# A change to a kernel

A Trainium2 kernel in raw Bass for eight cores. Each change is traced through the code before it is run; then its result is given, and at the end why.

## The inputs

From the reference program:

~~~python
kernel_name = 'mk_seq_preln_d1_jaxref_1024_f5beac'
def setup_inputs(seed: int = 0):
    np.random.seed(seed)
    _w = jnp.asarray
    def _L0_attn_setup():
        import jax, jax.numpy as jnp
        import numpy as np
        HEADS = 16
        key = jax.random.key(seed)
        k0, k1, k2, k3 = jax.random.split(key, 4)
        B, S, E, D = (4, 2048, 1024, 64)
        return {'x': jax.random.normal(k0, (B, S, E), dtype=jnp.float32), 'Wq': jax.random.normal(k1, (E, D), dtype=jnp.float32) * E ** (-0.5), 'Wk': jax.random.normal(k2, (E, D), dtype=jnp.float32) * E ** (-0.5), 'Wv': jax.random.normal(k3, (E, D), dtype=jnp.float32) * E ** (-0.5)}
    _L0_attn_in = _L0_attn_setup()
    def _L0_ffn_setup():
        import jax, jax.numpy as jnp
        import numpy as np
        DIM = 1024
        def _reference_tuple_inner(x, W_r, W_k, W_v, mu_r, mu_k):
            B, T, C = x.shape
            x_prev = jnp.concatenate([jnp.zeros((B, 1, C), x.dtype), x[:, :-1, :]], axis=1)
            xr = mu_r * x + (1.0 - mu_r) * x_prev
            xk = mu_k * x + (1.0 - mu_k) * x_prev
            r = jax.nn.sigmoid(jnp.einsum('btc,dc->btd', xr, W_r))
            k = jnp.einsum('btc,dc->btd', xk, W_k)
            k_act = jnp.square(jax.nn.relu(k))
            out = r * jnp.einsum('btc,dc->btd', k_act, W_v)
            new_state = x[:, -1, :]
            return (out, new_state)
        key = jax.random.key(seed)
        ks = jax.random.split(key, 6)
        B, T, C = (8, 2048, DIM)
        x = jax.random.normal(ks[0], (B, T, C), dtype=jnp.float32)
        s = 1.0 / np.sqrt(C)
        W_r = jax.random.uniform(ks[1], (C, C), jnp.float32, -s, s)
        W_k = jax.random.uniform(ks[2], (C, C), jnp.float32, -s, s)
        W_v = jax.random.uniform(ks[3], (C, C), jnp.float32, -s, s)
        mu_r = jax.random.uniform(ks[4], (C,), jnp.float32)
        mu_k = jax.random.uniform(ks[5], (C,), jnp.float32)
        return {'x': x, 'W_r': W_r, 'W_k': W_k, 'W_v': W_v, 'mu_r': mu_r, 'mu_k': mu_k}
    _L0_ffn_in = _L0_ffn_setup()
    _d = {
        "L0_attn_x": _L0_attn_in["x"],
        "L0_attn_Wq": _L0_attn_in["Wq"],
        "L0_attn_Wk": _L0_attn_in["Wk"],
        "L0_attn_Wv": _L0_attn_in["Wv"],
        "L0_ffn_W_r": _L0_ffn_in["W_r"],
        "L0_ffn_W_k": _L0_ffn_in["W_k"],
        "L0_ffn_W_v": _L0_ffn_in["W_v"],
        "L0_ffn_mu_r": _L0_ffn_in["mu_r"],
        "L0_ffn_mu_k": _L0_ffn_in["mu_k"],
    }
    _x0 = _d["L0_attn_x"]
    _d["L0_attn_x"] = jax.random.normal(jax.random.fold_in(jax.random.key(seed), 1), (4, 4096, 1024), dtype=_x0.dtype)
    del _x0
    return _d
~~~

## The kernel

This version passes the check below. Parts that the changes do not touch are left out, as marked.

~~~python
import numpy as np
from contextlib import ExitStack
import concourse.bass as bass
import concourse.mybir as mybir
from concourse.bass_utils import run_bass_kernel_spmd
F32 = mybir.dt.float32
BF16 = mybir.dt.bfloat16
AF = mybir.ActivationFunctionType
ALU = mybir.AluOpType
AX = mybir.AxisListType
S = 4096
C = 1024
D = 64
CT = 8
KT = 32
TT = 32
# ... lines 17 to 26 stand in the diff
LN2OUT = list(range(16))
_PROGRAM_CACHE = {}
def unit_order():
    groups = [[], [], [], [], [], [], [], []]
    for kt in range(4):
        for n in range(4):
            groups[n].append((kt, 512 * n, 512))
    for kt in range(4, 8):
        groups[1].append((kt, 0, 1024))
    for kt in range(8, 12):
        groups[2].append((kt, 0, 1024))
    for kt in range(4, 12):
        groups[3].append((kt, 1024, 1024))
    for kt in range(12, 16):
        for i0 in (0, 1024):
            groups[3].append((kt, i0, 1024))
    for kt in range(16, 20):
        for i0 in (0, 1024):
            groups[4].append((kt, i0, 1024))
    for kt in range(16):
        groups[5].append((kt, 2048, 1024))
    for kt in range(16):
        groups[7].append((kt, 3072, 1024))
    for kt in range(16, 20):
        for i0 in (2048, 3072):
            groups[7].append((kt, i0, 1024))
    for kt in range(20, 32):
        for i0 in (0, 1024, 2048, 3072):
            groups[7].append((kt, i0, 1024))
# ... lines 56 to 71 stand in the diff
    NU = len(units)
    g_first = {}
    pieces = {}
# ... lines 75 to 96 left out
    for u in range(NB, NU):
        ready = [k for k in range(KT) if k not in out_pos and last_unit[k] + 4 <= u]
# ... lines 99 to 102 left out
    for kt in range(KT):
        if kt not in out_pos:
            out_pos[kt] = len(out_pos)
    out_seq = sorted(out_pos, key=out_pos.get)
# ... lines 107 to 122 stand in the diff
        sp = e(nc.sbuf_tensor("sp", [128, TOWN], F32))
        nmean2 = e(nc.sbuf_tensor("nmean2", [128, TOWN], F32))
        vpe2 = e(nc.sbuf_tensor("vpe2", [128, TOWN], F32))
        rstd2 = e(nc.sbuf_tensor("rstd2", [128, TOWN], F32))
        nmr2 = e(nc.sbuf_tensor("nmr2", [128, TOWN], F32))
        negm = e(nc.sbuf_tensor("negm", [128, KT], F32))
        ellp = e(nc.sbuf_tensor("ellp", [128, KT * 8], F32))
        ell = e(nc.sbuf_tensor("ell", [128, KT], F32))
        rell = e(nc.sbuf_tensor("rell", [128, KT], F32))
        hx = e(nc.sbuf_tensor("hx", [128, 16], F32))
# ... lines 133 to 148 stand in the diff
        P0, = opens(p0_cm)
# ... lines 150 to 181 stand in the diff
                  nc.sbuf_tensor("tmp", [128, C], F32),
                  nc.sbuf_tensor("out_tok", [128, TOWN, D], F32),
                  nc.sbuf_tensor("rl", [128, 2, 1024], BF16)]
        dxk, rr, ka, tmp, out_tok, rl = [e(cm) for cm in r2b_cm]
        w8 = tmp[:, 0:512].rearrange("p (a d) -> p a d", d=D)
        od8 = tmp[:, 512:1024].rearrange("p (a d) -> p a d", d=D)
        F = [e(nc.psum_tensor(f"F{i}", [128, 1024], F32)) for i in range(2)]
# ... lines 189 to 194 stand in the diff
        closes(tb_cm)
# ... lines 196 to 209 stand in the diff
        D_WV2 = sem("D_WV2")
# ... lines 211 to 231 stand in the diff
        A_EXP = sem("A_EXP")
        V_VS = sem("V_VS")
        P_O = sem("P_O")
# ... lines 235 to 237 left out
        V_ST2 = sem("V_ST2")
# ... lines 239 to 257 left out
        P_H = sem("P_H")
        V_H = sem("V_H")
        G_H = sem("G_H")
# ... lines 261 to 269 stand in the diff
        LN2GRP = [(3, 8), (8, 16), (0, 3)]
        ln2_grp = lambda t_: 0 if 3 <= t_ < 8 else 1 if t_ >= 8 else 2
# ... lines 272 to 277 left out
        FSEQ = []
        for q in range(4):
            FSEQ += [(kind, q, i) for kind in "RKV" for i in range(4)]
        f_at = {p: i for i, p in enumerate(FSEQ)}
        f_unit = lambda *p: F[f_at[p] % 3]
# ... lines 283 to 318 stand in the diff
                             in_=x_in[t_ * 128:(t_ + 1) * 128, :]).then_inc(D_R[t_], 16)
            for s in range(NP2, 5):
                c0 = 16 + 128 * (LN2SEQ[s] % 8)
                sy.wait_ge(A_Z1, s + 1)
                sy.dma_start_transpose(out=z1T[:, :, c0:c0 + 128],
                                       in_=z1[:, s % 2, :]).then_inc(D_T2[s % 2], 16)
            for q in range(4):
                if q < 3:
                    for j in range(4):
# ... lines 328 to 334 left out
                        if q >= 1:
                            sy.wait_ge(V_XK, xk_n(q - 1))
# ... lines 337 to 340 left out
                for j in range(4):
                    t_ = 4 * FBLK[q] + j
                    for h, cs in enumerate(LASTCS if 4 * q + j == 15 else [slice(0, C)]):
                        sy.wait_ge(V_Y, 4 * q + j + 1 + h)
                        sy.dma_start(out=y_out[t_ * 128:(t_ + 1) * 128, cs],
                                     in_=x1[:, t_, cs]).then_inc(D_Y, 16)
# ... lines 347 to 392 stand in the diff
                g.wait_ge(D_R[t_], 16)
                n = 4 * t_
                g.tensor_tensor(fold[:, 0:512], x1[:, t_, 0:512], x1[:, t_, 512:1024],
                                ALU.add).then_inc(G_XF, 1)
                g.wait_ge(G_XF, n + 1)
                g.tensor_tensor(fold[:, 512:768], fold[:, 0:256], fold[:, 256:512],
                                ALU.add).then_inc(G_XF, 1)
                g.wait_ge(G_XF, n + 2)
                g.tensor_tensor(fold[:, 768:896], fold[:, 512:640], fold[:, 640:768],
                                ALU.add).then_inc(G_XF, 1)
# ... lines 403 to 411 left out
            for i in (1, 2):
                a, b = LN2GRP[i]
                g.wait_ge(V_ST2, 7 * i + 6)
# ... lines 415 to 421 left out
            g.wait_ge(V_H, 7)
            g.tensor_tensor(hs[:, 4:5], hs[:, 3:4], mhalf[:, 0:1], ALU.pow).then_inc(G_H, 1)
# ... lines 424 to 540 stand in the diff
                             axis=AX.X).then_inc(V_VS, 1)
                v.wait_ge(V_VS, 3 * kt + 1)
                v.reciprocal(rell[:, kt:kt + 1], ell[:, kt:kt + 1]).then_inc(V_VS, 1)
                v.wait_ge(V_VS, 3 * kt + 2)
                v.tensor_scalar(vs[:, kt * D:(kt + 1) * D], vkt(kt),
                                rell[:, kt:kt + 1], None, ALU.mult).then_inc(V_VS, 1)
# ... lines 547 to 554 left out
            def ln2_stats(i):
# ... lines 556 to 561 left out
                if i:
                    v.wait_ge(V_ST2, n)
                v.scalar_tensor_tensor(w, xf[:, a:b, :], 0.125, o,
                                       ALU.mult, ALU.add).then_inc(V_ST2, 1)
                v.wait_ge(V_ST2, n + 1)
                v.scalar_tensor_tensor(od, bass.AP(so, a, [[TOWN, 128], [1, b - a], [0, D]]),
                                       -1.0 / D, o, ALU.mult, ALU.add).then_inc(V_ST2, 1)
                v.wait_ge(V_ST2, n + 3)
                v.tensor_tensor(w, w, od, ALU.mult).then_inc(V_ST2, 1)
                v.wait_ge(V_ST2, n + 4)
                v.reduce_sum(sp[:, a:b], w, axis=AX.X).then_inc(V_ST2, 1)
# ... lines 573 to 580 stand in the diff
                    v.wait_ge(A_SD, 1)
                    v.reciprocal(rstd2[:, a:b], vpe2[:, a:b]).then_inc(R_ST2, 1)
                v.wait_ge(V_ST2, 7 * i + 7)
                v.wait_ge(R_ST2, i + 1)
                v.tensor_tensor(nmr2[:, a:b], nmean2[:, a:b], rstd2[:, a:b],
                                ALU.mult).then_inc(V_NM, 1)
            def mix_d(c0, w, o, q, n_d):
                v.tensor_tensor(dxk[:, q % 2, :, o:o + w], z1T[:, :, c0:c0 + w],
                                z1T[:, :, c0 - 1:c0 + w - 1], ALU.subtract).then_inc(V_D, 1)
                v.wait_ge(V_D, n_d)
            def mix_r(c0, w, o, q):
                for ct in range(CT):
                    ins = v.scalar_tensor_tensor(
# ... lines 594 to 597 left out
            def mix_k(q):
                c0 = c_blk(q)
                v.wait_ge(V_XR, xr_n(q, 3))
                for ct in range(CT):
                    ins = v.scalar_tensor_tensor(
# ... lines 603 to 661 left out
            for q in range(4):
# ... lines 663 to 717 left out
                    mix_half(q + 1, 1)
                for j in range(0 if q else 3, 4):
# ... lines 720 to 801 stand in the diff
                t.matmul(f[:, 0:512], qk2[0:64, kt * 128:(kt + 1) * 128],
                         qk1[0:64, i0:i0 + 512], start=True, stop=True,
                         skip_group_check=True, tile_position=(0, 0)).then_inc(P_S, 1)
                if w == 1024:
                    t.matmul(f[:, 512:1024], qk1[64:128, kt * 128:(kt + 1) * 128],
                             qk2[64:128, i0 + 512:i0 + 1024], start=True, stop=True,
                             skip_group_check=True, tile_position=(64, 0)).then_inc(P_S, 1)
            def out_mm(kt):
                t.wait_ge(V_VS, 3 * kt + 3)
                for i, t_ in enumerate(LN2OUT):
                    ins = t.matmul(acc[:, t_, :], own_p(kt)[:, t_ * 128:(t_ + 1) * 128],
                                   vs[:, kt * D:(kt + 1) * D],
                                   start=(kt == out_seq[0] and i % 8 == 0), stop=(kt == KT - 1),
                                   skip_group_check=True)
# ... lines 816 to 913 stand in the diff
                    out_mm(out_after[u_])
            for kt in out_seq[len(out_after):]:
                out_mm(kt)
            t.wait_ge(A_EXP, NU)
            for kt in range(KT):
                for h in range(2):
                    ins = t.matmul(F[0][64 * h:64 * h + 64, 0:1],
# ... lines 921 to 923 left out
                                   skip_group_check=True,
                                   tile_position=(0, 64 * h))
                    if kt == KT - 1:
                        ins.then_inc(P_H, 1)
            def T2(s, n, to):
                t.wait_ge(A_Z1, n)
                for ct in range(CT):
                    src = (z1k[:, ct * 128:(ct + 1) * 128] if s == 0
                           else z1[:, s % 2, ct * 128:(ct + 1) * 128])
                    ins = t.transpose(to[:, ct, :], src, ident)
                ins.then_inc(P_T2, 1)
            def f_free(*p):
                if f_at[p] >= 3:
                    kind, q, i = FSEQ[f_at[p] - 3]
# ... lines 938 to 943 left out
            def R(q, j):
# ... lines 945 to 951 left out
                for ct in range(CT):
                    if q == 0 and j == 0:
                        t.wait_ge(V_XR, ct + 1)
                    for hh in range(2):
                        ins = t.matmul(f[:, hh * 512:(hh + 1) * 512],
# ... lines 957 to 979 left out
            def V(q, j):
# ... lines 981 to 984 left out
                if 4 * q + j == 15:
                    for cs in LASTCS:
                        for dt in range(CT):
                            ins = t.matmul(last_f(cs), ka[:, dt, j * 128:(j + 1) * 128],
# ... lines 989 to 993 left out
                for i in range(16):
# ... lines 995 to 997 left out
                    ins = t.matmul(f[:, hh * 512:(hh + 1) * 512],
# ... lines 999 to 1001 left out
                                   skip_group_check=True)
                ins.then_inc(P_F, 1)
            def warm(n):
                for i in range(n):
                    t.matmul(F[1][:, 0:512], ident, qk2[:, 0:512], start=True, stop=True,
                             skip_group_check=True)
# ... lines 1008 to 1015 left out
            for q in range(4):
# ... lines 1017 to 1022 left out
                if q == 0:
                    t.wait_ge(V_C, 2)
                    t.wait_ge(V_H, 3)
                    t.matmul(tf[1][:, 0:16], onesf[:, :], hx[:, :], start=True, stop=True,
                             skip_group_check=True).then_inc(P_H, 1)
        @block.scalar
# ... lines 1029 to 1038 stand in the diff
                    sc.wait_ge(V_MX, g_first[u_] + 1)
                if i0 == 0 and kt >= 20:
                    sc.wait_ge(P_O, out_pos[kt - 4] + 1)
                if i0 < 2048:
                    dst = own_p(kt)[:, i0:i0 + w]
                elif i0 == 2048:
                    dst = junk[:, u_ % 3, :]
                else:
                    dst = junkL[:, u_ % 3, 31 - kt:31 - kt + 1024]
                sc.wait_ge(P_S, ps_after[u_])
# ... lines 1049 to 1065 stand in the diff
            sc.activation(out_tok[:, 3:8, :], acc[:, 3:8, :], AF.Copy).then_inc(A_TOK, 1)
            sc.wait_ge(P_O, KT + 1)
            sc.activation(out_tok[:, 8:16, :], acc[:, 8:16, :], AF.Copy).then_inc(A_TOK, 1)
            sc.activation(out_tok[:, 0:3, :], acc[:, 0:3, :], AF.Copy).then_inc(A_TOK, 1)
            def ln2_apply(s):
# ... lines 1071 to 1079 left out
                sc.activation(z1k[:, :] if s == 0 else z1[:, s % 2, :], x1[:, t_, :],
                              AF.Identity,
                              bias=nmr2[:, t_:t_ + 1],
                              scale=rstd2[:, t_:t_ + 1]).then_inc(A_Z1, 1)
# ... lines 1084 to 1137 left out
def kernel(L0_attn_x, L0_attn_Wq, L0_attn_Wk, L0_attn_Wv,
           L0_ffn_W_r, L0_ffn_W_k, L0_ffn_W_v, L0_ffn_mu_r, L0_ffn_mu_k):
    x = np.ascontiguousarray(np.asarray(L0_attn_x, dtype=np.float32))
    Wq = np.asarray(L0_attn_Wq, dtype=np.float32)
    Wk = np.asarray(L0_attn_Wk, dtype=np.float32)
    Wv = np.asarray(L0_attn_Wv, dtype=np.float32)
    Wr = np.asarray(L0_ffn_W_r, dtype=np.float32)
    Wkf = np.asarray(L0_ffn_W_k, dtype=np.float32)
    Wvf = np.asarray(L0_ffn_W_v, dtype=np.float32)
    mur = np.asarray(L0_ffn_mu_r, dtype=np.float32)
    muk = np.asarray(L0_ffn_mu_k, dtype=np.float32)
# ... lines 1149 to 1161 stand in the diff
    in_maps = []
    for c in range(8):
# ... lines 1164 to 1178 stand in the diff
    for c in range(8):
        b, h = c // 2, c % 2
        y[b, h * 2048:(h + 1) * 2048] = np.asarray(res.results[c]["y_out"])
    return y
~~~

## The check

Each version is built for the chip and then run in the instruction-level simulator with its race detector on. The run must end, and the outputs must be finite and agree with the reference within bounds. A version can fail by a data race, a semaphore race, a deadlock, NaN or inf, wrong values, a read of memory that it has not written, or a refusal by the build. The simulator fills memory that was never written with NaN and refuses most reads of bytes that still belong to an earlier tile. The race detector takes semaphore waits and drains, with what follows from them, as order. Queue order serves between TensorE's matmuls and transposes, except in the row-tile case below; on another engine it does not order a compute instruction's write after an earlier compute instruction's read, whatever the distance. It also counts as data races, when nothing orders them, two engines on one PSUM bank and 32-partition quadrant, reads included; two matmuls from different row tiles of one tiling mode into one bank and quadrant; and two Pool instructions in which different Q7 cores both read or both write the same 16 partitions, the cores being counted from each operand's start partition. A wait on an engine's compute instruction covers its earlier compute instructions. Most reads of SBUF or PSUM bytes last written under another tensor's name are refused, padding included.

## Change 1, to the kernel above

~~~diff
--- before.py
+++ after.py
@@ -17,10 +17,8 @@
 TOWN = 16
 EPS = 1e-5
 RC = 1.0 / C
-NPT = 16
-NA = 12
-NSC = 4
-NF2 = 20
+NX = [1, 1, 1, 1, 2, 2, 4, 4, 4, 4, 4, 4]
+NF2 = 48
 NB = 64
 FBLK = [1, 2, 3, 0]
 LN2SEQ = [3] + list(range(4, 16)) + [0, 1, 2]
@@ -56,16 +54,16 @@
     return groups
 def build_program():
     nc = bass.Bass("TRN2", target_bir_lowering=False)
-    x_in = nc.dram_tensor("x_in", [S, C], F32, kind="ExternalInput").ap()
-    wqk_in = nc.dram_tensor("wqk_in", [128, 8 * 128], F32, kind="ExternalInput").ap()
-    wv_in = nc.dram_tensor("wv_in", [128, 8 * D], F32, kind="ExternalInput").ap()
+    x_in = nc.dram_tensor("x_in", [2048, C], F32, kind="ExternalInput").ap()
+    xt_in = nc.dram_tensor("xt_in", [TT, 128, C], F32, kind="ExternalInput").ap()
+    wqkv_in = nc.dram_tensor("wqkv_in", [128, CT * 192], F32, kind="ExternalInput").ap()
     wr_in = nc.dram_tensor("wr_in", [128, 8 * C], F32, kind="ExternalInput").ap()
     wk_in = nc.dram_tensor("wk_in", [128, 8 * C], F32, kind="ExternalInput").ap()
     wv2_in = nc.dram_tensor("wv2_in", [128, 8 * C], F32, kind="ExternalInput").ap()
     mu_in = nc.dram_tensor("mu_in", [128, 16], F32, kind="ExternalInput").ap()
     xh_in = nc.dram_tensor("xh_in", [128, 8], F32, kind="ExternalInput").ap()
     hmask_in = nc.dram_tensor("hmask_in", [128, 1], F32, kind="ExternalInput").ap()
-    idsw_in = nc.dram_tensor("idsw_in", [128, 256], F32, kind="ExternalInput").ap()
+    id_in = nc.dram_tensor("id_in", [128, 128], F32, kind="ExternalInput").ap()
     y_out = nc.dram_tensor("y_out", [2048, C], F32, kind="ExternalOutput").ap()
     groups = unit_order()
     units = [u for g in groups for u in g]
@@ -107,16 +105,20 @@
     ctx = ExitStack()
     e = ctx.enter_context
     with ctx:
-        idsw = e(nc.sbuf_tensor("idsw", [128, 256], BF16))
+        identf = e(nc.sbuf_tensor("identf", [128, 128], F32))
+        identb = e(nc.sbuf_tensor("identb", [128, 128], BF16))
+        identc = e(nc.sbuf_tensor("identc", [128, 128], BF16))
+        onesb = e(nc.sbuf_tensor("onesb", [128, 128], BF16))
+        wmean = e(nc.sbuf_tensor("wmean", [128, 192], F32))
+        gj = e(nc.sbuf_tensor("gj", [128, 2, 128], BF16))
         mu = e(nc.sbuf_tensor("mu", [128, 16], F32))
         hmask = e(nc.sbuf_tensor("hmask", [128, 1], F32))
         xh = e(nc.sbuf_tensor("xh", [128, 8], F32))
         onesf = e(nc.sbuf_tensor("onesf", [128, 128], F32))
         mhalf = e(nc.sbuf_tensor("mhalf", [128, 2], F32))
         dumb = e(nc.sbuf_tensor("dumb", [128, 4], F32))
-        bnst = e(nc.sbuf_tensor("bnst", [128, 4, 12], F32))
-        ag = e(nc.sbuf_tensor("ag", [128, TT, 2], F32))
         nmean = e(nc.sbuf_tensor("nmean", [128, TT], F32))
+        ssq = e(nc.sbuf_tensor("ssq", [128, TT], F32))
         vpe = e(nc.sbuf_tensor("vpe", [128, TT], F32))
         rstd = e(nc.sbuf_tensor("rstd", [128, TT], F32))
         so = e(nc.sbuf_tensor("so", [128, TOWN], F32))
@@ -133,16 +135,18 @@
         hs = e(nc.sbuf_tensor("hs", [128, 8], F32))
         hz = e(nc.sbuf_tensor("hz", [128, 8], F32))
         junkL = e(nc.sbuf_tensor("junkL", [128, 3, 1024 + KT], BF16))
-        vs = e(nc.sbuf_tensor("vs", [128, KT * D], BF16))
         def opens(cms):
             return [cm.__enter__() for cm in cms]
         def closes(cms):
             for cm in reversed(cms):
                 cm.__exit__(None, None, None)
-        wqk_cm = [nc.sbuf_tensor("wqk", [128, 8, 128], BF16),
-                  nc.sbuf_tensor("wv", [128, 8, D], BF16)]
-        wqk, wv = opens(wqk_cm)
-        closes(wqk_cm)
+        wc_cm = [nc.sbuf_tensor("wqkvc", [128, CT, 194], BF16)]
+        wqkvc, = opens(wc_cm)
+        closes(wc_cm)
+        vs = e(nc.sbuf_tensor("vs", [128, KT * D], BF16))
+        w_cm = [nc.sbuf_tensor("wqkv", [128, CT, 192], BF16)]
+        wqkv, = opens(w_cm)
+        closes(w_cm)
         xf_cm = [nc.sbuf_tensor("xf", [128, TOWN, D], F32)]
         xf, = [e(cm) for cm in xf_cm]
         p0_cm = [nc.sbuf_tensor("P0", [128, 16, 2048], BF16)]
@@ -150,32 +154,29 @@
         closes(p0_cm)
         x1_cm = [nc.sbuf_tensor("x1", [128, TOWN, C], F32)]
         x1, = [e(cm) for cm in x1_cm]
-        r1a_cm = [nc.sbuf_tensor("xst", [128, 8, C], F32),
-                  nc.sbuf_tensor("zst", [128, 8, C], BF16),
-                  nc.sbuf_tensor("zT", [128, 2, 8, 1024], BF16)]
-        xst, zst, zT = opens(r1a_cm)
+        r1a_cm = [nc.sbuf_tensor("xT", [128, TT, CT, 128], BF16)]
+        xT, = opens(r1a_cm)
         closes(r1a_cm)
         r1b_cm = [nc.sbuf_tensor("wr", [128, 8, C], BF16),
                   nc.sbuf_tensor("wk", [128, 8, C], BF16),
                   nc.sbuf_tensor("wv2", [128, 8, C], BF16),
                   nc.sbuf_tensor("z1T", [128, 8, 1040], BF16)]
         wr, wk, wv2, z1T = [e(cm) for cm in r1b_cm]
-        fold_cm = [nc.sbuf_tensor("fold", [128, 896], F32)]
-        fold, = opens(fold_cm)
+        fold_cm = [nc.sbuf_tensor("fold", [128, 896], F32),
+                   nc.sbuf_tensor("qkv", [128, KT, 192], BF16)]
+        fold, qkv = opens(fold_cm)
         closes(fold_cm)
         r1c_cm = [nc.sbuf_tensor("xr", [128, 8, 512], BF16),
                   nc.sbuf_tensor("z1", [128, 2, C], BF16),
                   nc.sbuf_tensor("z1k", [128, C], BF16),
                   nc.sbuf_tensor("fill1", [128, 448], F32)]
         xr, z1, z1k, _f1 = [e(cm) for cm in r1c_cm]
-        r2a_cm = [nc.sbuf_tensor("qk1", [128, S], BF16),
-                  nc.sbuf_tensor("qk2", [128, S], BF16),
+        r2a_cm = [nc.sbuf_tensor("qk", [128, 2, S], BF16),
                   nc.sbuf_tensor("Prot", [128, 4, 2048], BF16),
-                  nc.sbuf_tensor("junk", [128, 3, 1024], BF16),
-                  nc.sbuf_tensor("vT", [128, 2, 512], BF16),
-                  nc.sbuf_tensor("v_sb", [128, 4, 2, 4, D], BF16)]
-        qk1, qk2, Prot, junk, vT, v_sb = opens(r2a_cm)
+                  nc.sbuf_tensor("junk", [128, 3, 1024], BF16)]
+        qk, Prot, junk = opens(r2a_cm)
         closes(r2a_cm)
+        qk1, qk2 = qk[:, 0, :], qk[:, 1, :]
         r2b_cm = [nc.sbuf_tensor("dxk", [128, 2, 8, 512], BF16),
                   nc.sbuf_tensor("rr", [128, 4, C], BF16),
                   nc.sbuf_tensor("ka", [128, 8, 512], BF16),
@@ -189,6 +190,12 @@
         tx_cm = [nc.psum_tensor(f"tx{i}", [128, 8, 128], BF16) for i in range(2)]
         tx = opens(tx_cm)
         closes(tx_cm)
+        pj_cm = [nc.psum_tensor(f"pj{i}", [128, 512], F32) for i in range(4)]
+        pj = opens(pj_cm)
+        closes(pj_cm)
+        mt_cm = [nc.psum_tensor(f"mt{i}", [128, 2, 512], BF16) for i in range(4)]
+        mt = opens(mt_cm)
+        closes(mt_cm)
         F.append(e(nc.psum_tensor("F2", [128, 1024], F32)))
         tb_cm = [nc.psum_tensor(f"tb{i}", [128, 8, 128], BF16) for i in range(2)]
         tb = opens(tb_cm)
@@ -196,14 +203,14 @@
         tf_cm = [nc.psum_tensor(f"tf{i}", [128, 512], F32) for i in range(2)]
         tf = opens(tf_cm)
         closes(tf_cm)
+        mxp = pj[3]
+        mxt = mt[3][:, :, 0:256]
         acc = e(nc.psum_tensor("acc", [128, TOWN, D], F32))
         sem = lambda name: e(nc.semaphore(name))
         D_ID = sem("D_ID")
-        D_WQK = sem("D_WQK")
-        D_WV = sem("D_WV")
+        D_W = sem("D_W")
         D_C = sem("D_C")
-        D_X = [sem(f"D_X{s}") for s in range(8)]
-        D_ZT = [sem(f"D_ZT{s}") for s in range(8)]
+        D_XT = [sem(f"D_XT{s}") for s in range(len(NX))]
         D_R = [sem(f"D_R{t}") for t in range(TOWN)]
         D_WR = sem("D_WR")
         D_WK = sem("D_WK")
@@ -211,21 +218,14 @@
         D_T2 = [sem(f"D_T2{i}") for i in range(2)]
         D_Y = sem("D_Y")
         V_C = sem("V_C")
+        P_CS = sem("P_CS")
+        V_W = sem("V_W")
+        P_PR = sem("P_PR")
         V_ST = sem("V_ST")
-        V_SC = sem("V_SC")
         G_ST = sem("G_ST")
-        G_Z = sem("G_Z")
+        V_E = sem("V_E")
         P_T = sem("P_T")
-        A_T = sem("A_T")
         V_T = sem("V_T")
-        P_QK = sem("P_QK")
-        V_QK = sem("V_QK")
-        P_SW = sem("P_SW")
-        V_SW = sem("V_SW")
-        P_V = sem("P_V")
-        V_V = sem("V_V")
-        P_VT = sem("P_VT")
-        V_VT = sem("V_VT")
         P_MX = sem("P_MX")
         V_MX = sem("V_MX")
         P_S = sem("P_S")
@@ -261,9 +261,10 @@
         block = e(nc.Block())
         def own_p(kt):
             return P0[:, kt, :] if kt < 16 else Prot[:, kt % 4, :]
-        zt_n = lambda i: 16 * ((i - NPT) // 8 + 1)
+        xt_of = [n for n, w in enumerate(NX) for _ in range(w)]
+        xt_at = [sum(NX[:n]) for n in range(len(NX))]
         def vkt(kt):
-            return v_sb[:, kt // 8, (kt // 4) % 2, kt % 4, :]
+            return qkv[:, kt, 128:192]
         c_blk = lambda q: 16 + 512 * (FBLK[q] % 2)
         xr_n = lambda q, j: 8 + j if q == 0 else 2 * q + 10 + j // 2
         xk_n = lambda q: 8 + q
@@ -283,36 +284,10 @@
         t2_n = lambda s: 16 * ((s - NP2) // 2 + 1)
         @block.sync
         def _(sy):
-            def load_x(i):
-                if i >= 8:
-                    sy.wait_ge(G_Z, i - 7)
-                sy.dma_start(out=xst[:, i % 8, :],
-                             in_=x_in[i * 128:(i + 1) * 128, :]).then_inc(D_X[i % 8], 16)
-            def turn_z(i):
-                sc = i // 8
-                sy.wait_ge(G_Z, i + 1)
-                if i % 8 == 0:
-                    sy.wait_ge(P_QK, 2 * (sc - 2) + 2)
-                    sy.wait_ge(P_V, 2 * (sc - 2) + 2)
-                sy.dma_start_transpose(
-                    out=zT[:, sc % 2, :, (i % 8) * 128:(i % 8 + 1) * 128],
-                    in_=zst[:, i % 8, :]).then_inc(D_ZT[i % 8], 16)
-            for i in range(24):
-                load_x(i)
-            for i in range(16, 20, 2):
-                turn_z(i)
-                turn_z(i + 1)
-                load_x(i + 8)
-                load_x(i + 9)
-            for i in range(20, 24):
-                turn_z(i)
-            for i in range(28, TT):
-                load_x(i)
+            sy.dma_start(out=identf[:, :], in_=id_in).then_inc(D_ID, 16)
             sy.dma_start(out=mu[:, :], in_=mu_in).then_inc(D_C, 16)
             sy.dma_start(out=hmask[:, :], in_=hmask_in).then_inc(D_C, 16)
             sy.dma_start(out=xh[:, :], in_=xh_in).then_inc(D_C, 16)
-            for i in range(24, TT):
-                turn_z(i)
             for t_ in range(TOWN):
                 sy.wait_ge(P_O, out_pos[t_] + 1)
                 sy.dma_start(out=x1[:, t_, :],
@@ -347,46 +322,18 @@
             sy.wait_ge(D_Y, 16 * (TOWN + 2))
         @block.gpsimd
         def _(g):
-            g.dma_start(out=idsw[:, :], in_=idsw_in).then_inc(D_ID, 16)
-            g.wait_ge(D_X[1], 16)
-            g.dma_start(out=wqk[:, :, :].rearrange("p a b -> p (a b)"),
-                        in_=wqk_in).then_inc(D_WQK, 16)
-            g.wait_ge(V_C, 2)
-            def scale(h):
-                sl = slice(2 * h, 2 * h + 2)
-                if h < NSC:
-                    n = h
-                    g.wait_ge(V_SC, 2 * h + 2)
-                else:
-                    n = NSC + 3 * (h - NSC) + 2
-                    g.wait_ge(V_ST, 6 * h + 6)
-                    g.tensor_scalar(nmean[:, sl], ag[:, sl, 0], -1.0, None,
-                                    ALU.mult).then_inc(G_ST, 1)
-                    g.tensor_scalar(vpe[:, sl], ag[:, sl, 1], EPS, None,
-                                    ALU.add).then_inc(G_ST, 1)
-                    g.wait_ge(G_ST, n)
-                g.tensor_tensor(rstd[:, sl], vpe[:, sl],
-                                bass.AP(mhalf, 0, [[2, 128], [0, 2]]),
+            g.dma_start(out=wqkv[:, :, :].rearrange("p a b -> p (a b)"),
+                        in_=wqkv_in).then_inc(D_W, 16)
+            for n, w in enumerate(NX):
+                i = xt_at[n]
+                g.dma_start(out=xT[:, i:i + w, :, :].rearrange("p n a b -> p n (a b)"),
+                            in_=xt_in[i:i + w].rearrange("n p c -> p n c")).then_inc(D_XT[n], 16)
+            g.wait_ge(V_C, 1)
+            for i in range(TT):
+                g.wait_ge(V_ST, 3 * i + 3)
+                g.tensor_tensor(rstd[:, i:i + 1], vpe[:, i:i + 1], mhalf[:, 0:1],
                                 ALU.pow).then_inc(G_ST, 1)
-                g.wait_ge(G_ST, n + 1)
-            def apply(i):
-                if NPT <= i - 8:
-                    g.wait_ge(D_ZT[i % 8], zt_n(i - 8))
-                elif i >= 8:
-                    g.wait_ge(P_T, i - 7)
-                g.tensor_scalar(zst[:, i % 8, :], xst[:, i % 8, :],
-                                nmean[:, i:i + 1], rstd[:, i:i + 1],
-                                ALU.add, ALU.mult).then_inc(G_Z, 1)
-            for h in range(TT // 2):
-                scale(h)
-                apply(2 * h)
-                apply(2 * h + 1)
-                if h == 1:
-                    g.dma_start(out=wv[:, :, :].rearrange("p a b -> p (a b)"),
-                                in_=wv_in).then_inc(D_WV, 16)
-            g.wait_ge(G_Z, TT)
-            for i in range(TT - 8, TT):
-                g.wait_ge(D_ZT[i % 8], zt_n(i))
+            g.wait_ge(P_PR, TT)
             g.dma_start(out=wr[:, :, :].rearrange("p a b -> p (a b)"),
                         in_=wr_in).then_inc(D_WR, 16)
             for t_ in range(TOWN):
@@ -424,117 +371,58 @@
         @block.vector
         def _(v):
             v.memset(mhalf[:, :], -0.5).then_inc(V_C, 1)
+            v.memset(onesb[:, :], 1.0).then_inc(V_C, 1)
+            v.memset(dumb[:, :], 0.0).then_inc(V_C, 1)
             v.memset(onesf[:, :], 1.0).then_inc(V_C, 1)
-            v.memset(dumb[:, :], 0.0).then_inc(V_C, 1)
-            def stats_a(i):
-                v.wait_ge(D_X[i % 8], 16 * (i // 8 + 1))
-                v.bn_stats(bnst[:, i % 4, 0:6], xst[:, i % 8, 0:512]).then_inc(V_ST, 1)
-            def stats_b(i):
-                v.bn_stats(bnst[:, i % 4, 6:12], xst[:, i % 8, 512:1024]).then_inc(V_ST, 1)
+            v.memset(wqkvc[:, :, 192:194], 1.0).then_inc(V_W, 1)
+            v.wait_ge(D_ID, 16)
+            v.tensor_copy(identb[:, :], identf[:, :]).then_inc(V_C, 1)
+            v.tensor_scalar(identc[:, :], identf[:, :], RC, None, ALU.mult).then_inc(V_C, 1)
+            v.wait_ge(P_CS, 1)
+            v.tensor_scalar(wmean[:, :], mxp[:, 0:192], RC, None, ALU.mult).then_inc(V_W, 1)
+            v.wait_ge(V_W, 2)
+            for h in range(2):
+                v.tensor_tensor(wqkvc[:, 4 * h:4 * h + 4, 0:192], wqkv[:, 4 * h:4 * h + 4, :],
+                                bass.AP(wmean, 0, [[192, 128], [0, 4], [1, 192]]),
+                                ALU.subtract).then_inc(V_W, 1)
+            def stats(i):
+                b = pj[i % 3]
+                v.wait_ge(P_PR, i + 1)
+                v.tensor_scalar(nmean[:, i:i + 1], b[:, 192:193], -RC, None,
+                                ALU.mult).then_inc(V_ST, 1)
+                v.scalar_tensor_tensor(gj[:, i % 2, :], b[:, 256:384], EPS * C, identc[:, :],
+                                       ALU.add, ALU.mult,
+                                       accum_out=ssq[:, i:i + 1]).then_inc(V_ST, 1)
                 v.wait_ge(V_ST, 3 * i + 2)
-                v.bn_aggr(ag[:, i, :], bnst[:, i % 4, :]).then_inc(V_ST, 1)
-            def stats(i):
-                stats_a(i)
-                stats_b(i)
-            def t_evac(i):
-                v.wait_ge(P_T, i + 1)
-                v.tensor_copy(zT[:, i // 8, :, (i % 8) * 128:(i % 8 + 1) * 128],
-                              tx[i % 2][:, :, :]).then_inc(V_T, 1)
-            def qk_evac(n):
-                v.wait_ge(P_QK, n + 1)
-                v.tensor_copy(qk1[:, n * 512:(n + 1) * 512], tf[0][:, :]).then_inc(V_QK, 1)
-            def sw_evac(n):
-                v.wait_ge(P_SW, n + 1)
-                v.tensor_copy(qk2[:, n * 512:(n + 1) * 512], tf[1][:, :]).then_inc(V_SW, 1)
-            def v_evac(sc):
-                v.wait_ge(P_V, 2 * sc + 2)
-                v.tensor_copy(vT[:, sc % 2, :], tf[1][:, :]).then_inc(V_V, 1)
-            def vt_evac(sc):
-                v.wait_ge(P_VT, sc + 1)
-                v.tensor_copy(v_sb[:, sc, :, :, :],
-                              tb[1][:, 0:4, :].rearrange("p m (h d) -> p h m d", d=D)
-                              ).then_inc(V_VT, 1)
+                v.scalar_tensor_tensor(vpe[:, i:i + 1], nmean[:, i:i + 1], nmean[:, i:i + 1],
+                                       ssq[:, i:i + 1], ALU.mult, ALU.subtract,
+                                       reverse1=True).then_inc(V_ST, 1)
+            def qkv_evac(i):
+                v.wait_ge(G_ST, i + 1)
+                v.tensor_scalar(qkv[:, i, :], pj[i % 3][:, 0:192], rstd[:, i:i + 1], None,
+                                ALU.mult).then_inc(V_E, 1)
+            def t_evac(p):
+                v.wait_ge(P_T, p + 1)
+                v.tensor_copy(qk[:, :, 256 * p:256 * p + 256],
+                              mxt[:, :, :]).then_inc(V_T, 1)
             def mx(n):
                 v.wait_ge(P_MX, n + 1)
                 v.reduce_max(negm[:, 4 * n:4 * n + 4],
-                             tf[0][:, :].rearrange("p (a b) -> p a b", b=128),
+                             mxp[:, :].rearrange("p (a b) -> p a b", b=128),
                              axis=AX.X, negate=True).then_inc(V_MX, 1)
-            for h in range(NSC):
-                stats(2 * h)
-                stats(2 * h + 1)
-                sl = slice(2 * h, 2 * h + 2)
-                v.wait_ge(V_ST, 6 * h + 6)
-                v.tensor_scalar(nmean[:, sl], ag[:, sl, 0], -1.0, None,
-                                ALU.mult).then_inc(V_SC, 1)
-                v.tensor_scalar(vpe[:, sl], ag[:, sl, 1], EPS, None,
-                                ALU.add).then_inc(V_SC, 1)
-            stats(8)
-            qk_evac(0)
-            stats_a(9)
-            sw_evac(0)
-            stats_b(9)
-            mx(0)
-            stats(10)
-            stats(11)
-            stats(12)
-            stats_a(13)
-            qk_evac(1)
-            stats_b(13)
-            sw_evac(1)
-            stats_a(14)
-            mx(1)
-            stats_b(14)
-            stats(15)
-            qk_evac(2)
-            stats_a(16)
-            sw_evac(2)
-            mx(2)
-            t_evac(12)
-            t_evac(13)
-            stats_b(16)
-            v_evac(0)
-            stats_a(17)
-            t_evac(14)
+            for i in range(TT):
+                stats(i)
+                if i >= 1:
+                    qkv_evac(i - 1)
+                if i >= 3 and i % 2 == 1:
+                    t_evac((i - 3) // 2)
+                if i == 5:
+                    mx(0)
+                elif i >= 10 and i % 4 == 2:
+                    mx((i - 6) // 4)
+            qkv_evac(TT - 1)
             t_evac(15)
-            stats_b(17)
-            vt_evac(0)
-            stats(18)
-            qk_evac(3)
-            stats_a(19)
-            sw_evac(3)
-            mx(3)
-            stats_b(19)
-            stats(20)
-            stats(21)
-            v_evac(1)
-            stats(22)
-            vt_evac(1)
-            stats(23)
-            stats(24)
-            stats(25)
-            qk_evac(4)
-            sw_evac(4)
-            mx(4)
-            stats(26)
-            stats(27)
-            qk_evac(5)
-            stats_a(28)
-            sw_evac(5)
-            mx(5)
-            stats_b(28)
-            stats(29)
-            v_evac(2)
-            stats(30)
-            vt_evac(2)
-            stats(31)
-            qk_evac(6)
-            sw_evac(6)
-            mx(6)
-            qk_evac(7)
-            sw_evac(7)
             mx(7)
-            v_evac(3)
-            vt_evac(3)
             for kt in range(KT):
                 v.wait_ge(A_EXP, last_unit[kt] + 1)
                 v.reduce_sum(ell[:, kt:kt + 1], ellp[:, 8 * kt:8 * kt + pieces[kt]],
@@ -573,8 +461,8 @@
                 v.wait_ge(V_ST2, n + 5)
                 v.scalar_tensor_tensor(vpe2[:, a:b], sp[:, a:b], 1.0 / D, vpe[:, a:b],
                                        ALU.mult, ALU.add).then_inc(V_ST2, 1)
-                v.scalar_tensor_tensor(nmean2[:, a:b], so[:, a:b], -1.0 / D, ag[:, a:b, 0],
-                                       ALU.mult, ALU.subtract).then_inc(V_ST2, 1)
+                v.scalar_tensor_tensor(nmean2[:, a:b], so[:, a:b], -1.0 / D, nmean[:, a:b],
+                                       ALU.mult, ALU.add).then_inc(V_ST2, 1)
             def ln2_shift(i):
                 a, b = LN2GRP[i]
                 if i == 0:
@@ -720,82 +608,58 @@
                     result(q, j)
         @block.tensor
         def _(t):
-            ident = idsw[:, 0:128]
-            swap = idsw[:, 128:256]
-            def T(i):
-                t.wait_ge(G_Z, i + 1)
-                if i - 2 >= NA:
-                    t.wait_ge(V_T, i - 1 - NA)
-                elif i >= 2:
-                    t.wait_ge(A_T, i - 1)
-                for ct in range(CT):
-                    ins = t.transpose(tx[i % 2][:, ct, :],
-                                      zst[:, i % 8, ct * 128:(ct + 1) * 128], ident)
+            ident = identb[:, :]
+            def gram(i, a=0, b=CT, first=True):
+                for ct in range(a, b):
+                    t.matmul(pj[i % 3][:, 256:384], xT[:, i, ct, :], xT[:, i, ct, :],
+                             start=(first and ct == 0), stop=(ct == CT - 1),
+                             skip_group_check=True)
+            def proj(i, a=0, b=CT):
+                for ct in range(a, b):
+                    if i == 0 and ct % 4 == 0:
+                        t.wait_ge(V_W, 3 + ct // 4)
+                    ins = t.matmul(pj[i % 3][:, 0:193], xT[:, i, ct, :], wqkvc[:, ct, 0:193],
+                                   start=False, stop=(ct == CT - 1), skip_group_check=True)
+                if b == CT:
+                    ins.then_inc(P_PR, 1)
+            def PR(i, h):
+                if h == 0:
+                    t.wait_ge(D_XT[xt_of[i]], 16)
+                    if i >= 3:
+                        t.wait_ge(V_E, i - 2)
+                gram(i, 4 * h, 4 * h + 4)
+                proj(i, 4 * h, 4 * h + 4)
+            def T(p):
+                t.wait_ge(V_E, 2 * p + 2)
+                if p >= 1:
+                    t.wait_ge(V_T, p)
+                if p >= 2 and p % 2 == 0:
+                    t.wait_ge(V_MX, p // 2)
+                for j in range(2):
+                    i = 2 * p + j
+                    o = slice(128 * j, 128 * j + 128)
+                    t.transpose(mxt[:, 0, o], qkv[:, i, 0:128], ident)
+                    t.transpose(mxt[0:64, 1, o], qkv[:, i, 64:128], ident,
+                                tile_position=(0, 0))
+                    ins = t.transpose(mxt[64:128, 1, o], qkv[:, i, 0:64], ident,
+                                      tile_position=(0, 64))
                 ins.then_inc(P_T, 1)
-            def QK(n, a=0, b=CT):
-                if n == 0:
-                    t.wait_ge(D_WQK, 16)
-                if n < 3:
-                    t.wait_ge(A_T, 4 * n + 4)
-                elif n < 4:
-                    t.wait_ge(V_T, 4 * n + 4 - NA)
-                else:
-                    for i in range(4 * n, 4 * n + 4):
-                        t.wait_ge(D_ZT[i % 8], zt_n(i))
-                if n >= 1:
-                    t.wait_ge(V_MX, n)
-                for ct in range(a, b):
-                    ins = t.matmul(tf[0][:, :], wqk[:, ct, :],
-                                   zT[:, (n // 2) % 2, ct, (n % 2) * 512:(n % 2 + 1) * 512],
-                                   start=(ct == 0), stop=(ct == CT - 1),
-                                   skip_group_check=True)
-                if b == CT:
-                    ins.then_inc(P_QK, 1)
-            def SW(n):
-                t.wait_ge(V_QK, n + 1)
-                if n in (1, 2, 5, 7):
-                    t.wait_ge(V_SW, n)
-                elif n:
-                    t.wait_ge(V_VT, 1 if n == 3 else n // 2)
-                t.matmul(tf[1][:, :], swap, qk1[:, n * 512:(n + 1) * 512],
-                         start=True, stop=True, skip_group_check=True).then_inc(P_SW, 1)
             def MX(n):
-                h = slice(64, 128) if n else slice(0, 64)
-                kk, qq = (qk1, qk2) if n else (qk2, qk1)
-                t.wait_ge(V_QK, n + 1)
-                if n == 0:
-                    t.wait_ge(V_SW, 1)
+                h = slice(64, 128)
+                t.wait_ge(V_T, 2 * n + 2)
                 for a in range(4):
                     kt = 4 * n + a
-                    ins = t.matmul(tf[0][:, a * 128:(a + 1) * 128],
-                                   kk[h, kt * 128:(kt + 1) * 128], qq[h, 0:512:4],
+                    ins = t.matmul(mxp[:, a * 128:(a + 1) * 128],
+                                   qk1[h, kt * 128:(kt + 1) * 128], qk2[h, 0:512:4],
                                    start=True, stop=True, skip_group_check=True,
-                                   tile_position=(64 if n else 0, 0))
+                                   tile_position=(64, 0))
                 ins.then_inc(P_MX, 1)
-            def VP(sc, a=0, b=CT):
-                if sc == 0:
-                    t.wait_ge(D_WV, 16)
-                t.wait_ge(V_SW, 2 * sc + 2 if sc else 3)
-                for ct in range(a, b):
-                    for h in range(2):
-                        ins = t.matmul(tf[1][64 * h:64 * h + 64, :], wv[:, ct, :],
-                                       zT[:, sc % 2, ct, h * 512:(h + 1) * 512],
-                                       start=(ct == 0), stop=(ct == CT - 1),
-                                       skip_group_check=True, tile_position=(0, 64 * h))
-                        if ct == CT - 1:
-                            ins.then_inc(P_V, 1)
-            def VT(sc):
-                t.wait_ge(V_V, sc + 1)
-                for m in range(4):
-                    ins = t.transpose(tb[1][:, m, :],
-                                      vT[:, sc % 2, m * 128:(m + 1) * 128], ident)
-                ins.then_inc(P_VT, 1)
             def fill(u_):
                 kt, i0, w = units[u_]
                 if u_ in g_first:
-                    t.wait_ge(V_SW, g_first[u_] + 1)
+                    t.wait_ge(V_T, 2 * g_first[u_] + 2)
                 if u_ == NF2:
-                    t.wait_ge(V_T, NPT - NA)
+                    t.wait_ge(V_E, TT)
                 if f_prev[u_] >= 0:
                     t.wait_ge(A_EXP, f_prev[u_] + 1)
                 f = F[f_of[u_]]
@@ -816,98 +680,50 @@
                     if i == 15 or kt == KT - 1 and i == 7:
                         ins.then_inc(P_O, 1)
             begun = 0
+            ready = 0
+            n_units = [sum(len(g) for g in groups[:n + 1]) for n in range(len(groups))]
             def scores(n):
                 nonlocal begun
                 for _ in range(n):
                     fill(begun)
                     begun += 1
-            def QK2(n):
-                QK(n, 0, 4)
-                scores(1)
-                QK(n, 4, CT)
-            def VP2(sc):
-                VP(sc, 0, 4)
-                scores(1)
-                VP(sc, 4, CT)
-            t.wait_ge(D_ID, 16)
-            T(0)
-            T(1)
-            T(2)
-            T(3)
-            QK(0)
-            T(4)
-            T(5)
-            SW(0)
-            T(6)
-            MX(0)
-            scores(1)
-            T(7)
-            scores(1)
-            QK(1, 0, 4)
-            T(8)
-            scores(1)
-            QK(1, 4, CT)
-            T(9)
-            scores(1)
-            SW(1)
-            MX(1)
-            T(10)
-            T(11)
-            scores(2)
-            QK2(2)
-            scores(1)
-            T(12)
-            scores(1)
-            SW(2)
-            MX(2)
-            T(13)
-            scores(1)
-            VP2(0)
-            scores(1)
-            T(14)
+            t.wait_ge(V_C, 2)
+            for _ in range(40):
+                t.matmul(F[0][:, 0:128], onesb[:, :], onesb[:, :], start=True, stop=True,
+                         skip_group_check=True)
+            t.wait_ge(D_W, 16)
+            for ct in range(CT):
+                ins = t.matmul(mxp[:, 0:192], onesb[:, :], wqkv[:, ct, :], start=(ct == 0),
+                               stop=(ct == CT - 1), skip_group_check=True)
+            ins.then_inc(P_CS, 1)
+            t.wait_ge(D_XT[0], 16)
+            gram(0)
+            t.wait_ge(D_XT[1], 16)
+            gram(1)
+            proj(0)
+            proj(1)
+            t.wait_ge(V_C, 5)
+            for i in range(2, TT):
+                for h in range(2):
+                    PR(i, h)
+                    if i >= 6 and begun < ready:
+                        scores(1)
+                if i % 2 == 1:
+                    T((i - 3) // 2)
+                if i == 5:
+                    MX(0)
+                    ready = n_units[0]
+                elif i >= 10 and i % 4 == 2:
+                    MX((i - 6) // 4)
+                    ready = n_units[(i - 6) // 4]
             scores(1)
             T(15)
-            VT(0)
-            scores(3)
-            QK2(3)
-            scores(2)
-            SW(3)
             scores(1)
-            MX(3)
-            VP2(1)
-            scores(4)
-            VT(1)
-            scores(6)
-            QK2(4)
-            scores(2)
-            SW(4)
-            MX(4)
-            scores(7)
-            QK2(5)
-            scores(2)
-            SW(5)
-            MX(5)
-            scores(1)
-            VP2(2)
-            scores(1)
-            VT(2)
-            scores(6)
-            QK2(6)
-            scores(2)
-            SW(6)
-            MX(6)
-            scores(2)
-            QK2(7)
-            scores(2)
-            SW(7)
             MX(7)
-            scores(1)
-            VP2(3)
-            scores(1)
-            VT(3)
-            assert begun == NB
+            scores(NF2 - begun)
+            scores(NB - begun)
             t.wait_ge(V_MX, 8)
-            t.wait_ge(V_VT, 4)
+            t.wait_ge(V_E, TT)
             for u_ in range(NB, NU):
                 fill(u_)
                 if u_ in out_after:
@@ -1029,10 +845,6 @@
         def _(sc):
             sc.wait_ge(V_C, 3)
             sc.activation(dumb[:, 1:2], dumb[:, 0:1], AF.Exp)
-            def t_evac(i):
-                sc.wait_ge(P_T, i + 1)
-                sc.activation(zT[:, i // 8, :, (i % 8) * 128:(i % 8 + 1) * 128],
-                              tx[i % 2][:, :, :], AF.Copy).then_inc(A_T, 1)
             def exps(u_):
                 kt, i0, w = units[u_]
                 if u_ in g_first:
@@ -1049,17 +861,7 @@
                 sc.activation(dst, F[f_of[u_]][:, 0:w], AF.Exp, bias=negm[:, kt:kt + 1],
                               accum_out=ellp[:, ell_col[u_]:ell_col[u_] + 1]
                               ).then_inc(A_EXP, 1)
-            for i in range(8):
-                t_evac(i)
-            exps(0)
-            exps(1)
-            t_evac(8)
-            exps(2)
-            t_evac(9)
-            exps(3)
-            for i in range(10, NA):
-                t_evac(i)
-            for u_ in range(4, NU):
+            for u_ in range(NU):
                 exps(u_)
             sc.activation(dumb[:, 2:3], dumb[:, 0:1], AF.Sqrt)
             sc.wait_ge(P_O, KT)
@@ -1149,13 +951,11 @@
     def rows(w):
         n = w.shape[1]
         return np.ascontiguousarray(w.reshape(8, 128, n).transpose(1, 0, 2).reshape(128, 8 * n))
-    wqk = rows(np.concatenate([Wq, Wk], axis=1))
-    wv = rows(Wv)
+    wqkv = rows(np.concatenate([Wq, Wk, Wv], axis=1))
     wr, wk, wv2 = rows(Wr.T), rows(Wkf.T), rows(Wvf.T)
     mu_sb = np.ascontiguousarray(
         np.concatenate([mur.reshape(8, 128).T, muk.reshape(8, 128).T], axis=1))
     ident = np.eye(128, dtype=np.float32)
-    idsw = np.ascontiguousarray(np.concatenate([ident, np.roll(ident, 64, axis=1)], axis=1))
     if "nc" not in _PROGRAM_CACHE:
         _PROGRAM_CACHE["nc"] = build_program()
     nc = _PROGRAM_CACHE["nc"]
@@ -1164,15 +964,17 @@
         b, h = c // 2, c % 2
         own = x[b, h * 2048:(h + 1) * 2048]
         other = x[b, (1 - h) * 2048:(2 - h) * 2048]
-        xp = np.ascontiguousarray(np.concatenate([own, other], axis=0))
+        xp = np.concatenate([own, other], axis=0)
+        xt = np.ascontiguousarray(
+            xp.reshape(TT, 128, CT, 128).transpose(0, 3, 2, 1)).reshape(TT, 128, C)
         in_maps.append({
-            "x_in": xp,
-            "wqk_in": wqk, "wv_in": wv,
+            "x_in": np.ascontiguousarray(own), "xt_in": xt,
+            "wqkv_in": wqkv,
             "wr_in": wr, "wk_in": wk, "wv2_in": wv2,
             "mu_in": mu_sb,
             "xh_in": np.ascontiguousarray(xp[S - 1].reshape(8, 128).T),
             "hmask_in": np.full((128, 1), float(h), dtype=np.float32),
-            "idsw_in": idsw,
+            "id_in": ident,
         })
     res = run_bass_kernel_spmd(nc, in_maps, core_ids=list(range(8)))
     y = np.empty((4, S, C), dtype=np.float32)
~~~

### Trace

1. Hunks in order.
   - Constants: `NX` is added, `NF2` goes 20→48, and `NPT`, `NA` and `NSC` go.
   - DRAM: `xt_in`, `wqkv_in` and `id_in` are new. `x_in` shrinks to 2048 rows.
   - SBUF: `identf/identb/identc/onesb/wmean/gj/ssq` are new. `wqkvc` lies under `vs`, `wqkv` under `xf`, `xT` under `wr..z1T`, and `qkv` follows `fold` under `xr/z1/z1k`. `qk` replaces `qk1`, `qk2`.
   - PSUM: `pj`, `mt`, `mxp`, `mxt`.
   - Semaphores: `D_W`, `D_XT`, `P_CS`, `V_W`, `P_PR` and `V_E` are added; many go.
   - Sync: the x pipeline goes. Pool: x loads and one pow per tile.
   - Vector: new statistics and evacuation. `nmean2` takes `nmean`.
   - Tensor: gram, proj, T and MX are new, with a new schedule. Scalar: its evacuations go.
   - Host: transposed x.

2. SBUF space, in bytes per partition with small tensors rounded up to 32. Identities, `onesb`, `wmean`, `gj`: 2560. `mu` through `dumb`: 704. `nmean/ssq/vpe/rstd`: 512. The six TOWN vectors: 384. `negm/ellp/ell/rell`: 1408. `hx/hs/hz`: 128. `junkL`: 6336. `vs` + `xf`: 8192. `x1`: 65536. r1b + r1c: 65792 + 16128 = 81920. r2b: 45056. The sum is 212736 against about 212,800, so it fits by about 100. The closed regions stay below their tops: `xT` 65536 < 65792, `fold`+`qkv` 15872 < 16128, `qk`+`Prot`+`junk` 38912 < 45056.

3. PSUM map. F0 and F1 take banks 0–3. `pj0..3` and `mt0..3` take banks 4–7. F2 takes 4 and 5, `acc` 6 and 7. So `mxp` and `mxt` are both bank 7.

4. Is each alias free before its new name is written?
   - `vs` over `wqkvc`: vector passed `P_PR` 32 in `stats(31)` before any `vs` write, so proj is done.
   - `xf` over `wqkv`: `g.wait_ge(P_PR, TT)` covers proj(0), which waited `V_W` 4, after the last read of `wqkv`.
   - `wr` over `xT`: the same wait covers gram and proj 31; PE had waited every `D_XT`.
   - `z1`, `z1k` over `qkv`: scalar waits `P_O` ≥ KT before `out_tok`, and the last `out_mm` waits `V_VS` 96, so every `vs` read of `qkv` is over. The vector's `xr` writes depend on `z1T`, hence on that chain. The lines in `mix_r` are partly left out.
   - `qk2` still sits at bytes 8192–16383 of the region, as before, so `warm` reads the same bytes relative to `dxk`.

5. Renumbered `V_C`: mhalf 1, onesb 2, dumb 3, onesf 4, identb 5, identc 6. Pool waits 1 for `mhalf`, PE 2 for `onesb`, scalar 3 for `dumb`. The late `t.wait_ge(V_C, 2)` before the `onesf` matmul no longer covers `onesf` by itself. `t.wait_ge(V_C, 5)` stands earlier in the PE stream, so 4 is already met. `identc` is read on vector in `stats(0)`. That follows `P_PR` 1, which follows `V_W` 4, an increment later than `identc`.

6. Weight centring. `wmean` is the column sum × 1/1024, read after `P_CS`. `v.wait_ge(V_W, 2)` guards it on the same engine. `wqkv` reached vector through PE's `D_W` wait. Columns 192–193 are memset to 1 and proj reads 0:193, so every byte is written. Algebra: x·(W − mean W) equals (x − mean x)·W.

7. Accumulation in one bank. `gram(i)` starts at ct 0 on columns 256:384 and clears the bits of the whole bank over four quadrants. proj, always `start=False`, first writes after that on columns 0:193, finds clear bits and overwrites, then adds. No second start falls in that bank before `P_PR`. The Trainium skill's PSUM page gives this as a valid idiom: first_mm only on the first matmul issued in the bank, groups on disjoint columns. In PR the halves alternate gram 0–3, proj 0–3, gram 4–7, proj 4–7; only ct 0 starts.

8. Statistics. `nmean` = −sum/C. `ssq` = Σ(gram + EPS·C)·I/C = E[x²] + eps, if the accumulator adds over the row. `vpe` with `reverse1` gives ssq − mean², as wanted. The wait `3*i+2` covers both sources. There is at most one PSUM tensor input each; the accumulator goes to fp32 SBUF. Reuse of `gj[:, i%2]` is write after write with the `V_ST` wait of tile i−1 between. Pool pow waits `3*i+3` and touches only SBUF; `qkv_evac` waits `G_ST`. `nmean2` now adds the already negated mean: the sign is right.

9. pj reuse: PR(3) waits `V_E` 1, PR(17) 15, PR(31) 29; each is evacuation i−3, which follows `stats(i-3)` on vector. Banks 4–6 never see PE and vector together.

10. Bank 7.
    - T(0) waits `V_E` 2, after vector's `wmean` read.
    - T(1) waits `V_T` 1.
    - MX(0) waits `V_T` 2.
    - T(2) waits `V_T` 2 and `V_MX` 1.
    - T(14) waits `V_MX` 7, and MX(7) waits `V_T` 16.
    - Each switch of name or row tile thus has a vector round trip. The two 64-column transposes are different column tiles on disjoint partitions, with all rows in each. T fills all of `mxt` on every partition, and MX fills all 512 columns of `mxp`, so no read meets another name's bytes.
    - Pairs in the 2-byte transposes are aligned, unit step, even count.

11. Layout: `qk1` holds q on 0–63 and k on 64–127; `qk2` holds k then q. Both `fill` matmuls and MX pair k with q on equal partitions.

12. Is there a circular wait? PE at i=5: T(1) needs `V_E` 4, vector's iteration 4. MX(0) needs t_evac(1), in vector iteration 5 after stats(5), whose P_PR 6 is out. At i=10, MX(1) needs `V_T` 4 from vector iteration 9. At i=11, T(4) needs `V_MX` 2, from vector iteration 10. At i=31, T(14) needs mx(6), from iteration 30. T(15) needs `V_E` 32; before that evacuation the last count vector needs from PE is P_T 15, issued. No cycle.

13. Scores. Group sizes 4, 8, 8, 20, 8, 16, 0, 72; cumulative 4, 12, 20, 40, 48, 64, 64, 136. Begun reaches 4 after i=7, 12 after 14, 20 after 18, 28 after 22, 36 after 26, 46 after 31. Two single calls make 48 before MX(7); then 0 and 16 make 64 = NB. Unit 48 is the first allowed on F2 and waits `V_E` 32, freeing banks 4 and 5. Group n waits `V_T` 2n+2, i.e. 512(n+1) tokens, enough for its kt and i0. exps wait on `V_MX`, whose MX precedes the units. The lines setting `f_of` are left out. `out_mm` starts after `V_MX` 8 and `V_E` 32, so banks 6 and 7 are free. The 40 warm matmuls in F0 are separated from fill(0) by `V_T` 2.

14. Loads. `NX` sums to 32 over 12 semaphores of 16 each. The casts fp32→bf16 are issued from Pool, as the Trainium skill's DMA page requires; `identf` has no cast and goes by sync. Host transpose (0,3,2,1) gives [tile, c, ct, token], matching `rows`. x1 reads only rows below 2048.

15. Weighing: no race, cycle, stale read or wrong index was found. What stays open is builder acceptance of `tile_position` on a transpose and of `accum_out` on `scalar_tensor_tensor`, on which the Trainium skill does not say. The riskiest new access is `mxt`/`mxp` sharing bank 7, closed by `t.wait_ge(V_MX, p // 2)` and `t.wait_ge(V_T, 2 * n + 2)`. The forecast is a pass.

Verdict before the run: it passes the check (chance of passing: 77 in 100).

### Result

The version passed the check.

## Why change 1 passed

A near version failed with a data race:

~~~text
PsumBankConflict: PSUM bank conflict (core 0): DVE READ(mt3) and the earlier PE WRITE(mt3) both use PSUM bank 7, partitions 0-31, and nothing orders them: the earlier instruction is PE instruction #758 and engine DVE is only synchronized with PE instructions through #754.
Prior Instruction I-2165 :  PE Matmult out=[dt.bfloat16@mt3_set+128:[[1024, 128], [1, 128]]] in=[dt.bfloat16@identb_set:[[128, 128], [1, 128]], dt.bfloat16@qkv_set+5568:[[6144, 128], [1, 128]]] start_tensor_calc=True stop_tensor_calc=True is_transpose=True tile_size=(128, 128) tile_position=(0, 0) 
[cut]
~~~

From that version to this one:

~~~diff
--- before.py
+++ after.py
@@ -422,5 +422,4 @@
                     mx((i - 6) // 4)
             qkv_evac(TT - 1)
-            t_evac(14)
             t_evac(15)
             mx(7)
@@ -718,5 +717,4 @@
                     MX((i - 6) // 4)
                     ready = n_units[(i - 6) // 4]
-            T(14)
             scores(1)
             T(15)
~~~

The place most easily broken is PSUM bank 7, where `mxp` and `mxt` share one bank between PE and Vector. In `T(p)` the guard is `t.wait_ge(V_T, p)`, and Vector's `t_evac(p)` waits `P_T` at p + 1. Both counts are right only if each p is issued exactly once per engine. The loops give p = 0 to 14 at odd i from 3 to 31, then `T(15)` and `t_evac(15)`: 16 of each.

The near version issued `T(14)` and `t_evac(14)` again after the loop. The repeated `T(14)` waits for `V_E` 30, `V_T` 14 and `V_MX` 7, all already met by the first `T(14)`, so it can rewrite `mxt` while Vector reads it. The message fits. `qkv_set+5568` is 29 × 192, tile 29, the second tile of p = 14. PE #758 is its first transpose there. With six transposes per `T`, #754 would be the last of the first `T(14)`, which raised `P_T` to 15. The reader is likely one of the two `t_evac(14)` reads, since both wait only for `P_T` 15.

Deleting both repeats restores the one-to-one counts. That two engines may not share a bank and quadrant unordered comes from the message and the Trainium skill's PSUM page. Behaviour on a chip was not run.

The trace in hindsight. The forecast was right. Steps 10 and 12 decided it: bank 7 changes hands through `P_T` and `V_T`, through `P_MX` and `V_MX`, and at the start through `P_CS` and `V_E`, and `T(14)` is placed at i = 31 with `T(15)` after it. Neither step counted all the calls of `T` against `P_T`, the count on which the near version broke.

The recount gives 212736 bytes of SBUF, 136 units, 46 begun after i = 31, and 48 then 64 after the later calls.

Step 4 leans on left-out lines of `mix_r`, and step 13 on those that set `f_of`. The result settles, for builder and simulator, the two doubts left in step 15: `tile_position` on a transpose and `accum_out` on `scalar_tensor_tensor`.

To carry over. When a pipeline is moved into a loop with a hand-written tail and its semaphore targets are computed from the index, list the indices that the loop issues on each engine and check that the tail repeats or skips none. A repeated index finds its waits already met and leaves a shared PSUM bank unguarded.
